# A change to a kernel

A Trainium2 kernel in raw Bass. Each change is traced through the code before it is run; then its result is given, and at the end why.

## The inputs

From the reference program:

~~~python
kernel_name = 'mk_seq_postln_d1_jaxref_r8_6f9bcb'
~~~

The reference program's inputs, by name, type and shape:

~~~text
L0_attn_x: float32 [4, 512, 256]
L0_attn_A_log: float32 [256, 16]
L0_attn_D: float32 [256]
L0_attn_W_x: float32 [96, 256]
L0_attn_W_dt: float32 [256, 64]
L0_attn_b_dt: float32 [256]
L0_ffn_router_w: float32 [256, 8]
L0_ffn_w1: float32 [8, 256, 1024]
L0_ffn_w2: float32 [8, 512, 256]
L0_ffn_w_gate: float32 [256, 1024]
L0_ffn_w_up: float32 [256, 1024]
L0_ffn_w_down: float32 [1024, 256]
~~~

## The kernel

This version passes the check below. Parts that the changes do not touch are left out, as marked.

~~~python
from contextlib import ExitStack
import numpy as np
import concourse.bass as bass
from concourse import mybir
P = 128
NB = 4
L = 512
T = NB * L
D = 256
DT = D // P
NS = 16
GC = P // NS
NG = D // GC
NQ = NG // 4
R = 64
XR = R + 2 * NS
TT = L // P
E = 8
INTER = 512
SI = 1024
NI = SI // P
# ... lines 22 to 27 stand in the diff
F32R = mybir.dt.float32r
BF16 = mybir.dt.bfloat16
I32 = mybir.dt.int32
# ... lines 31 to 33 left out
ds = bass.ds
PREP = ["dp", "z0", "z1", "B", "C"]
TURN = ["turn0", "turn1"]
GATES = [f"{w}{i}" for i in range(NI) for w in "gu"]
BANK = {"down0": 0, "dp": 1, "z0": 2, "z1": 1, "down1": 0, "turn0": 2, "turn1": 1, "B": 0, "back0": 1, "back1": 2,
# ... lines 39 to 44 stand in the diff
             14: ["logits", "C", "g0"], 15: ["u0"], 16: ["tokens", "g1"], 17: ["u1"], 18: ["g2"], 19: ["u2"],
# ... lines 46 to 59 stand in the diff
POOL_0 = {21: ["lo0", "lo1"]}
# ... lines 61 to 71 left out
LAST, REST = NB - 1, NB - 2
# ... lines 73 to 79 left out
def count_uses():
# ... lines 81 to 93 left out
    for m, name in AFTER:
        name, _, piece = name.partition(".")
        if name != "quad" and piece in ("", "0"):
            use(m, name, k)
# ... lines 98 to 114 stand in the diff
            size = int(np.prod(shape[1:])) * (2 if dt == BF16 else 4)
            if offset is None:
                offset = top[0]
                top[0] += (size + 31) // 32 * 32
            return nc.alloc_sbuf_tensor_at(name, shape, dt, offset=offset)
        def sem(name):
            return ctx.enter_context(nc.semaphore(name))
        pk = at("pack", [P, NPACK])
        def col(name, rows=P):
            o, n = COL[name]
            return pk[0:rows, o:o + n]
        ident = col("ident")
        rev, region = col("rev"), col("region")
        lower = at("lower", [P, 2, P], BF16)
        bn = at("bn", [P, TT, 6])
        mv = at("mv", [P, TT, 2])
        ve = at("ve", [P, TT])
        mhalf = at("mhalf", [P, TT])
# ... lines 133 to 140 stand in the diff
        key = at("key", [P, 2, TT, E])
# ... lines 142 to 148 left out
        ex = at("ex", [P, TT])
# ... lines 150 to 169 stand in the diff
        gh = at("gh", [P, 2, L])
        act_offset = top[0]
        act = at("act", [P, NI, L])
# ... lines 173 to 178 stand in the diff
        hl = [[None, None], [None, None]]
        bc = at("bc", [P, 2, 2, L], F32, epoch)
        rel = at("rel", [P, DT, L], F32, epoch + 8 * KB)
# ... lines 182 to 189 left out
        hc = at("hc", [P, 8, L], F32, epoch + 72 * KB)
        xT = at("xT", [P, DT, T], F32, epoch + 88 * KB)
        bx = at("bx", [P, 2, L], F32, epoch + 104 * KB)
# ... lines 193 to 199 stand in the diff
        assert end_scan <= nc.sbuf_usable_end, (end_scan, nc.sbuf_usable_end)
        w1_bytes = 2 * DT * 2 * INTER * 4
        w1_offset = epoch - E // 2 * w1_bytes
# ... lines 203 to 216 stand in the diff
        fin_bn = at("fin_bn", [P, NB * TT, 6])
        fin_mv = at("fin_mv", [P, NB * TT, 2])
        fin_ve = at("fin_ve", [P, NB * TT])
        fin_rs = at("fin_rs", [P, NB * TT])
# ... lines 221 to 227 stand in the diff
        gate_p, up_p = [bank[0], bank[2]], [bank[1], bank[3]]
        xt_p, at_p, out_p = bank[4], bank[5], bank[6:8]
# ... lines 230 to 239 stand in the diff
        drained = [sem(f"work_drained{k}") for k in range(NWORK)]
# ... lines 241 to 256 left out
        stats = sem("stats")
# ... lines 258 to 264 stand in the diff
        rt_step = sem("rt_step")
        ent_ready = sem("ent_ready")
        scattered = sem("scattered")
# ... lines 268 to 280 stand in the diff
        xbT_ready = sem("xbT_ready")
# ... lines 282 to 288 left out
        ob_ready = sem("ob_ready")
        added = sem("added")
        fin_in = [sem(f"fin_in{k}") for k in range(NB)]
        fin_rstd = sem("fin_rstd")
        padded = sem("padded")
# ... lines 294 to 298 left out
        block = ctx.enter_context(nc.Block())
        bc_flat = bc[:, :, :, :].rearrange("p a s l -> p (a s l)")
        def geometry(n):
# ... lines 302 to 309 stand in the diff
            return shared_banks[k]
        def drain_of(eng, m, name):
            k, u = USES[m, name]
            eng.wait_ge(drained[k], u)
        def drained_by(instr, m, name):
            instr.then_inc(drained[USES[m, name][0]], 1)
        def alone(eng):
            eng.sem_inc(passed, 1)
# ... lines 318 to 327 left out
        def _(pe):
# ... lines 329 to 339 left out
            def prep(m, name):
                if name == "dp":
                    pe.wait_ge(x_in, 16 * (m + 1))
                    w = fill(m, name)
                    for k in range(DT):
                        mm = nc.tensor.matmul(w[0:XR, :], col("wp")[:, k * XR:(k + 1) * XR],
                                              xT[:, k, m * L:(m + 1) * L], start=(k == 0), stop=(k == DT - 1))
                elif name in ("z0", "z1"):
                    w = fill(m, name)
# ... lines 349 to 355 stand in the diff
                    mm = nc.tensor.matmul(w[:, :], col("bcsel")[R:XR, o:o + P], dps[R:XR, :], start=True, stop=True)
                filled_by(mm, m, name)
# ... lines 358 to 372 left out
            def post(m, name):
                if name in ("turn0", "turn1"):
# ... lines 375 to 378 left out
                    for t in range(2):
                        for dt in range(DT):
                            mm = nc.tensor.transpose(w[:, t * D + dt * P:t * D + (dt + 1) * P],
                                                     rT[:, dt, (2 * i + t) * P:(2 * i + t + 1) * P], ident)
                    filled_by(mm, m, name)
                elif name in ("back0", "back1"):
                    dt = int(name[4])
                    if dt == 0:
# ... lines 387 to 393 stand in the diff
                    w = fill(m, name)
                    terms = [(x, k) for x in (xhi, xlo) for k in range(DT)]
                    for i, (x, k) in enumerate(terms):
                        mm = nc.tensor.matmul(w[0:2 * E, :], rw[:, k, :, :].rearrange("p s e -> p (s e)"), x[:, k, :],
# ... lines 398 to 421 left out
                else:
# ... lines 423 to 426 left out
                    for k in range(piece % 2 * NI // 2, (piece % 2 + 1) * NI // 2):
                        if i == 0 and t == 0:
                            pe.wait_ge(gated_ready[k % 2], NI // 2 * m + k // 2 + 1)
                        mm = nc.tensor.matmul(w[:, t * D:(t + 1) * D],
                                              act[:, k, (2 * i + t) * P:(2 * i + t + 1) * P], wd[:, k, :],
                                              start=(k == 0), stop=(k == NI - 1))
# ... lines 433 to 439 stand in the diff
            for b in range(NB):
                if b == 1:
                    pe.wait_ge(const_ready, SETUP_ACT)
                    pe.wait_ge(dconst, SETUP_DVE)
# ... lines 444 to 525 left out
        def _(se):
            act_ = nc.scalar.activation
            def prep(m, name):
# ... lines 529 to 544 left out
                elif name in ("B", "C"):
# ... lines 546 to 548 left out
                    drained_by(act_(bc[:, m % 2, "BC".index(name), :], w[:, :], ACT.Copy), m, name)
                else:
# ... lines 551 to 554 left out
                    act_(hi[i][:, :, :], (rel, lnt)[i][:, :, :], ACT.Copy).then_inc(hi_ready, 1)
# ... lines 556 to 574 stand in the diff
                    act_(xhi[:, dt, :], w[:, :], ACT.Copy).then_inc(xhi_ready, 1)
                elif name == "logits":
                    w = filled(se, m, name)
                    drained_by(act_(lgt[:, :], w[0:2 * E, :], ACT.Copy), m, name)
                elif name == "ex":
                    se.wait_ge(picked, m + 1)
                    act_(ex[:, :], gap[:, :], ACT.Exp).then_inc(ex_ready, 1)
                else:
                    i = int(name[1:])
# ... lines 584 to 589 stand in the diff
                    drained_by(act_(th[:, i % 2, :], w[:, :], ACT.Tanh, scale=0.5), m, name)
# ... lines 591 to 599 stand in the diff
            for dt in range(DT):
                act_(lnt[:, dt, :], lnt[:, dt, :], ACT.Exp, scale=-1.0).then_inc((first["exp"], z_exp)[dt], 1)
            for dt in range(DT):
                se.wait_ge((first["exp"], z_exp)[dt], 1)
                act_(lnt[:, dt, :], lnt[:, dt, :], ACT.Ln, bias=1.0).then_inc((first["log"], z_log)[dt], 1)
# ... lines 605 to 622 left out
            def split(j):
                e, k = divmod(j, DT)
                if e < E // 2:
                    se.wait_ge(early_in[e], 16)
                    if e < 2:
                        se.wait_ge(drive_in, NG * NB)
                    else:
# ... lines 630 to 642 stand in the diff
                split(j)
            def rows(i):
                se.wait_ge(xt_full, i + 1)
                if i >= 2:
                    se.wait_ge(up_full, i - 1)
                act_(xbT[:, i % 2, 0, :, :].rearrange("p k t -> p (k t)"), xt_p[:, 0:D],
                     ACT.Copy).then_inc(xb_hi_ready, 1)
            def silu(i):
# ... lines 651 to 666 stand in the diff
                split(j)
            silu(0)
            for i in range(NBLK):
# ... lines 670 to 684 left out
        def _(ve_):
# ... lines 686 to 715 left out
            def post(m, name):
# ... lines 717 to 745 left out
                elif name in ("first", "second"):
# ... lines 747 to 755 left out
                    if k == 0:
                        link(nc.vector.scalar_tensor_tensor(
                            out=lg2[:, :, :], in0=oh[:, 0], scalar=-3e38, in1=lg[:, :, :],
                            op0=ALU.mult, op1=ALU.add))
                    else:
# ... lines 761 to 770 stand in the diff
                elif name == "ranks":
                    w = filled(ve_, m, name)
# ... lines 773 to 776 left out
                    drained_by(tt(out=rk[:, :, :], in0=w[:, 0:TT * E].rearrange("p (t e) -> p t e", e=E),
# ... lines 778 to 785 left out
                elif name[0] == "u":
                    i = int(name[1:])
                    drain_of(ve_, m, f"g{i}")
                    w = filled(ve_, m, name)
                    drained_by(nc.vector.scalar_tensor_tensor(out=act[:, i, :], in0=th[:, i % 2, :], scalar=1.0,
                                                              in1=w[:, :], op0=ALU.add, op1=ALU.mult), m, name)
                    if i % 2 and m < LAST:
                        gate(m, i)
                else:
# ... lines 795 to 804 stand in the diff
                   op=ALU.mult).then_inc(gated_ready[i % 2], 1)
# ... lines 806 to 812 stand in the diff
            tt(out=rw[:, :, 1, :], in0=col("rw").rearrange("p (k e) -> p k e", e=E),
               in1=rw[:, :, 0, :].bitcast(F32), op=ALU.subtract).then_inc(dconst, 1)
            ve_.wait_ge(x_in, 16)
            for dt in range(DT):
                ve_.wait_ge((first["log"], z_log)[dt], 1)
                tt(out=rel[:, dt, :], in0=rel[:, dt, :], in1=lnt[:, dt, :],
                   op=ALU.add).then_inc((first["delta"], delta_ready)[dt], 1)
# ... lines 820 to 829 left out
            for b in range(NB):
                if b == 1:
                    ve_.wait_ge(dconst, SETUP_DVE)
                for n in range(NG):
# ... lines 834 to 844 left out
                    if b == 0 and n in SHARED_DVE:
                        side, k = divmod(SHARED_DVE[n], DT)
                        ve_.wait_ge(const_ready, SCAN_ACT + SHARED_DVE[n] + 1)
                        tt(out=wg_lo[:, side, k, :], in0=wg_raw[:, side, k, :],
                           in1=wg_hi[:, side, k, :].bitcast(F32), op=ALU.subtract).then_inc(dconst, 1)
            def split(j):
# ... lines 851 to 866 stand in the diff
            post(REST, "down1")
            for name in ("tokens", "first", "second", "u0", "ex", "ranks", "rows"):
                post(LAST, name)
# ... lines 870 to 905 left out
            info_link(nc.vector.tensor_copy(info[:, 0, :], btc[:, 2, :]))
            nc.vector.tensor_scalar_add(info[:, 1, :], btc[:, 7, :], float(E * REGION)).then_inc(info_ready, 1)
            for i in range(2, NI):
# ... lines 909 to 915 stand in the diff
                ve_.wait_ge(xb_hi_ready, i + 1)
                at_ = xbT[:, i % 2, :, :, :].rearrange("p s k t -> p s (k t)")
                tt(out=at_[:, 1, :], in0=xt_p[:, 0:D], in1=at_[:, 0, :].bitcast(F32),
                   op=ALU.subtract).then_inc(xbT_ready, 1)
            def gated(i):
                ve_.wait_ge(sg_ready, i + 1)
# ... lines 922 to 927 stand in the diff
                if i >= 2:
                    ve_.wait_ge(out_full, i - 1)
                nc.vector.tensor_copy(aT[:, i % 2, :], at_p[:, :]).then_inc(aT_ready, 1)
# ... lines 931 to 959 left out
        def _(po):
            def rstd_of(lo_, hi_, done, k, buffers):
                r = slice(lo_, hi_)
                mv, ve, mhalf, rstd, nbias = buffers
                var, mean = mv[:, r, 1:2].squeeze(2), mv[:, r, 0:1].squeeze(2)
                alone(po)
                po.tensor_scalar(out=ve[:, r], in0=var, scalar1=EPS, scalar2=None, op0=ALU.add).then_inc(rs_step, 1)
                own = 1 if mv is fin_mv else 0
                po.wait_ge(rs_step, 2 * k + 1 + own)
                po.tensor_tensor(out=rstd[:, r], in0=ve[:, r], in1=mhalf[:, r], op=ALU.pow)
                po.tensor_scalar(out=nbias[:, r], in0=mean, scalar1=-1.0, scalar2=None,
                                 op0=ALU.mult).then_inc(rs_step, 1)
                po.wait_ge(rs_step, 2 * k + 2 + own)
                alone(po)
                po.tensor_tensor(out=nbias[:, r], in0=nbias[:, r], in1=rstd[:, r], op=ALU.mult).then_inc(done, 1)
            def prep(m, name):
                i = int(name[2])
                po.wait_ge(hi_ready, DT * m + i + 1)
                po.wait_ge(moved, 128 * m)
                alone(po)
# ... lines 980 to 989 stand in the diff
                    alone(po)
                    po.tensor_tensor(out=act[:, i, :], in0=act[:, i, :], in1=gh[:, i % 2, :],
# ... lines 992 to 1006 stand in the diff
                        drain_of(po, b, "C")
                    if NG * b + n >= 8:
                        po.wait_ge(y_quads, NQ * b + (n - 8) // 4 + 1)
                    alone(po)
                    po.tensor_tensor(out=hc[:, n % 8, :], in0=h[:, n % 4, :], in1=bc[:, b % 2, 1, :],
# ... lines 1012 to 1062 stand in the diff
                    alone(sp)
                for i in range(2):
                    sp.wait_ge(lo_ready, DT * m + i + 1)
                    alone(sp)
                    for side, src in ((0, hi[i]), (1, lo[i])):
                        for up_ in range(2):
                            to = slice(64 * (up_ ^ side), 64 * (up_ ^ side) + 64)
                            sp.dma_start(hl[i][m % 2][to, up_::2, :].bitcast(F32),
# ... lines 1071 to 1084 stand in the diff
                    for side, src in ((0, hi[i]), (1, lo[i])):
# ... lines 1086 to 1090 left out
            for b in range(1, NB):
# ... lines 1092 to 1114 stand in the diff
            for e in (3, 2, 1):
                load_early(e)
            sp.wait_ge(decay_in, NG * LAST)
# ... lines 1118 to 1164 stand in the diff
                             acc_d[b * L:(b + 1) * L, :].rearrange("(t p) d -> p t d", p=P)).then_inc(fin_in[b], 16)
# ... lines 1166 to 1173 left out
def kernel(**inputs):
# ... lines 1175 to 1177 left out
    w_x, w_dt = np.asarray(inputs["L0_attn_W_x"]), np.asarray(inputs["L0_attn_W_dt"])
# ... lines 1179 to 1181 left out
    parts = {
        "wp": tiles(w_x.T).reshape(P, -1),
        "bdt": np.asarray(inputs["L0_attn_b_dt"]).reshape(DT, P).T,
        "dpar": np.asarray(inputs["L0_attn_D"]).reshape(DT, P).T,
        "alog": a_log,
        "rw": tiles(np.asarray(inputs["L0_ffn_router_w"])).reshape(P, -1),
    }
    row = np.arange(P)
# ... lines 1190 to 1196 left out
    bcsel = np.zeros((P, 2, P), np.float32)
    for k in range(2):
# ... lines 1199 to 1226 stand in the diff
            for n, a in arrays.items()}
    out = nc.dram_tensor("out", (T, D), F32, kind="ExternalOutput").ap()
# ... lines 1229 to 1231 left out
~~~

## The check

Each version is built for the chip and then run in the instruction-level simulator with its race detector on. The run must end, and the outputs must be finite and agree with the reference within bounds. A version can fail by a data race, a semaphore race, a deadlock, NaN or inf, wrong values, a read of memory that it has not written, or a refusal by the build. The simulator fills memory that was never written with NaN and refuses most reads of bytes that still belong to an earlier tile.

## Change 1, to the kernel above

~~~diff
--- before.py
+++ after.py
@@ -22,6 +22,7 @@
 NBLK = (2 * T) // P + E - 1
 REGION = T
 NLIST = E * REGION + P
+ROW = D + 2
 TRASH = T
 EPS = 1e-5
 F32 = mybir.dt.float32
@@ -39,6 +40,7 @@
         "logits": 0, "C": 1, "g0": 2, "u0": 0, "tokens": 1, "g1": 2, "u1": 0, "g2": 1, "u2": 2, "ranks": 0,
         "g3": 1, "u3": 2, "g4": 0, "u4": 1, "g5": 2, "u5": 0, "g6": 1, "u6": 2, "g7": 0, "u7": 1}
 NWORK = 7
+NRAW = 4
 LATE = ["down0.2", "down0.3", "down0", "down1"] + [f"down1.{k}" for k in range(4)]
 TENSOR_AT = {0: ["down0.2", "dp"], 1: ["down0.3", "z0"], 2: ["z1"], 3: ["down1.0"],
              4: ["turn0", "turn1", "down1.1"], 5: ["down1.2"], 6: ["down1.3"], 10: ["B"], 11: ["back0", "back1"],
@@ -46,14 +48,14 @@
              20: ["ranks", "g3"], 21: ["u3"], 22: ["g4"], 23: ["u4"], 24: ["g5"], 25: ["u5"], 26: ["g6"],
              27: ["u6"], 28: ["g7"], 29: ["u7"], 30: ["down0.0"], 31: ["down0.1"]}
 SCALAR_AT = {1: ["dp"], 2: ["z0"], 3: ["z1"], 4: ["log"], 8: ["hi0"], 9: ["turn0", "turn1"], 10: ["hi1"], 11: ["B"],
-             12: ["back0", "back1"], 15: ["logits", "g0"], 16: ["C"], 17: ["g1"], 19: ["g2"], 20: ["ex"], 21: ["g3"],
+             12: ["back0", "back1"], 13: ["twin"], 15: ["logits", "g0"], 16: ["C"], 17: ["g1"], 19: ["g2"], 20: ["ex"], 21: ["g3"],
              23: ["g4"], 25: ["g5"], 27: ["g6"], 29: ["g7"]}
 VECTOR_AT = {3: ["down0"], 4: ["turn0", "turn1"], 6: ["delta"], 7: ["down1"], 8: ["dx"], 12: ["back0", "back1"],
              16: ["u0"], 17: ["tokens", "first"], 18: ["u1", "second"], 20: ["u2", "ex"], 21: ["ranks", "rows"],
              22: ["u3"], 24: ["u4"], 26: ["u5"], 28: ["u6"], 30: ["u7"]}
-POOL_AT = {5: ["turn0", "turn1"], 10: ["lo0"], 12: ["lo1"], 17: ["g0"], 21: ["g2"], 22: ["scatter0"],
+POOL_AT = {5: ["rstd"], 10: ["lo0"], 12: ["lo1"], 17: ["g0"], 19: ["tok"], 21: ["g2"], 22: ["scatter0"],
            23: ["scatter1"], 24: ["scatter2"], 25: ["g4"], 26: ["scatter3"], 27: ["scatter4"], 28: ["scatter5"],
-           29: ["g6"], 30: ["scatter6"], 31: ["scatter7"]}
+           29: ["g6", "scatter6"], 30: ["scatter7"]}
 TENSOR_0 = {10: ["dp"], 11: ["z0", "z1"], 17: ["B"], 20: ["C"]}
 SCALAR_0 = {10: ["dp"], 11: ["z0", "z1"], 15: ["log"], 18: ["B", "hi0"], 20: ["hi1"], 21: ["C"]}
 VECTOR_0 = {15: ["delta"], 17: ["dx"]}
@@ -98,17 +100,16 @@
             k = (k + 1) % NWORK
     return uses, held
 USES, HELD = count_uses()
-SCAN_ACT, SETUP_ACT, SCAN_DVE, SETUP_DVE = 4, 8, 6, 10
+SCAN_ACT, SETUP_ACT, SCAN_DVE, SETUP_DVE = 4, 8, 5, 9
 PACK = [("wp", DT * XR), ("bcsel", 2 * P), ("bdt", DT), ("dpar", DT), ("alog", NG), ("ysel", 4 * 32),
-        ("ident", P), ("lower", 2 * P), ("rw", DT * E), ("rev", E), ("region", E), ("expert", E), ("block", NBLK)]
+        ("ident", P), ("rw", DT * E), ("rev", E), ("region", E), ("expert", E), ("block", NBLK)]
 COL = {}
 for _name, _n in PACK:
     COL[_name] = (sum(n for _, n in COL.values()) if COL else 0, _n)
 NPACK = sum(n for _, n in PACK)
 def program(nc, A, out):
-    xn_d = nc.dram_tensor("xn_rows", [T + P, D], F32).ap()
     acc_d = nc.dram_tensor("acc_rows", [T + P, D], F32).ap()
-    list_d = nc.dram_tensor("slot_list", [NLIST, 2], I32).ap()
+    slot_d = nc.dram_tensor("slots", [NLIST, ROW], F32).ap()
     with ExitStack() as ctx:
         top = [(nc.sbuf_base + 63) // 64 * 64]
         def at(name, shape, dt=F32, offset=None):
@@ -133,8 +134,8 @@
         rstd = at("rstd", [P, TT])
         nbias = at("nbias", [P, TT])
         offs = at("offs", [P, T // P + 1, E])
-        lst_rows = at("lst_rows", [P, 4, 2], I32)
-        lst = at("lst", [P, 4, 2], I32)
+        lst = at("lst", [P, 8, 2])
+        tok = at("tok", [P, NB, TT], I32)
         lg = at("lg", [P, TT, E])
         lg2 = at("lg2", [P, TT, E])
         eq = at("eq", [P, 2, TT, E])
@@ -150,20 +151,21 @@
         den = at("den", [P, TT])
         posf = at("posf", [P, 2, TT])
         pos = at("pos", [P, NB, 2, TT], I32)
-        ent = at("ent", [P, NB, 2, TT, 2], I32)
         rw = at("rw", [P, DT, 2, E], F32R)
         cnt = at("cnt", [1, 5, E])
         cnti = at("cnti", [1, 2, E], I32)
         btw_offset = top[0]
-        btw = at("btw", [1, NBLK, E])
-        btc = at("btc", [1, 8, NBLK])
-        info = at("info", [1, 2, NBLK], I32)
+        btw = at("btw", [1, NBLK, E], F32, btw_offset)
+        btc = at("btc", [1, 8, NBLK], F32, btw_offset + 1248)
+        info = at("info", [1, 2, NBLK], I32, btw_offset + 2496)
         lgt = at("lgt", [2 * E, L], F32, btw_offset)
+        top[0] = btw_offset + 2816
         rT_offset = top[0]
         rT = at("rT", [P, DT, L])
-        xn4 = at("xn4", [P, TT, D])
         xhi = at("xhi", [P, DT, L], F32R)
         xlo = at("xlo", [P, DT, L], F32R)
+        xe_offset = top[0]
+        xe = at("xe", [P, 2, TT, ROW])
         wd = at("wd", [P, NI, D])
         th_offset = top[0]
         th = at("th", [P, 2, L])
@@ -173,6 +175,8 @@
         wg_hi = at("wg_hi", [P, 2, DT, SI], F32R)
         wg_lo = at("wg_lo", [P, 2, DT, SI], F32R)
         sel_raw = at("sel_raw", [P, 8, P], F32, th_offset)
+        lower_raw = at("lower_raw", [P, 2, P], F32, th_offset + 4096)
+        empty = at("empty", [P, ROW], F32, th_offset + 6144)
         wg_raw = at("wg_raw", [P, 2, DT, SI], F32, act_offset)
         epoch = top[0]
         KB = 1024
@@ -193,7 +197,6 @@
         sel = at("sel", [P, 8, P], F32R, epoch + 108 * KB)
         top[0] = epoch + 112 * KB
         dps = at("dps", [XR, L])
-        wdt = at("wdt", [R, D])
         aneg = at("aneg", [P, NG])
         dp1 = at("dp1", [P, DT])
         end_scan = top[0]
@@ -203,14 +206,13 @@
         assert w1_offset == th_offset - NI * D * 4
         w1 = at("w1", [P, E, 2, DT, 2 * INTER], F32R, w1_offset)
         w2 = at("w2", [P, E, INTER // P, D], F32, epoch + 64 * KB)
-        w1_raw = at("w1_raw", [P, 3, 2 * INTER], F32, epoch + 96 * KB)
-        sg = at("sg", [P, 2, INTER], F32, epoch + 108 * KB)
-        ab = at("ab", [P, 2, INTER], F32, epoch + 112 * KB)
-        assert epoch + 116 * KB <= nc.sbuf_usable_end
-        ob = at("ob", [P, 2, D], F32, rT_offset)
-        xb = at("xb", [P, 4, D], F32, rT_offset + 4 * KB)
-        xbT = at("xbT", [P, 2, 2, DT, P], F32R, rT_offset + 8 * KB)
-        aT = at("aT", [P, 2, INTER], F32, rT_offset + 12 * KB)
+        w1_raw = at("w1_raw", [P, NRAW, 2 * INTER], F32, epoch + 96 * KB)
+        sg = at("sg", [P, 2, INTER], F32, epoch + 96 * KB)
+        ab = at("ab", [P, 2, INTER], F32, epoch + 100 * KB)
+        xb = at("xb", [P, 4, D], F32, rT_offset)
+        xbT = at("xbT", [P, 2, 2, DT, P], F32R, rT_offset + 4 * KB)
+        aT = at("aT", [P, 2, INTER], F32, rT_offset + 8 * KB)
+        ob = at("ob", [P, 2, D], F32, xe_offset)
         top[0] = w1_offset
         fin = at("fin", [P, NB, TT, D])
         fin_o = at("fin_o", [P, NB, TT, D])
@@ -221,7 +223,6 @@
         fin_nb = at("fin_nb", [P, NB * TT])
         fin_half = at("fin_half", [P, NB * TT])
         assert top[0] <= w1_offset + E * w1_bytes
-        xn_last = nc.alloc_sbuf_tensor_at("xn_last", [P, TT, D], F32, offset=rT_offset)
         bank = [ctx.enter_context(nc.psum_tensor(f"bank{k}", [P, L], F32)) for k in range(8)]
         da, dxp, yp, work = bank[0:2], bank[2:4], bank[4], bank[5:8]
         shared_banks = [*work, *da, *dxp]
@@ -230,10 +231,13 @@
         packed = sem("packed")
         x_in = sem("x_in")
         sel_in = sem("sel_in")
-        wdt_in = sem("wdt_in")
         shared_in = sem("shared_in")
         down_in = sem("down_in")
-        ent_in = sem("ent_in")
+        tok_in = sem("tok_in")
+        lower_in = sem("lower_in")
+        empty_in = sem("empty_in")
+        twin_ready = sem("twin_ready")
+        tok_ready = sem("tok_ready")
         const_ready = sem("const_ready")
         dconst = sem("dconst")
         full = [sem(f"work_full{k}") for k in range(NWORK)]
@@ -258,7 +262,6 @@
         bn_step = sem("bn_step")
         rs_step = sem("rs_step")
         rstd_ready = sem("rstd_ready")
-        xn_out = sem("xn_out")
         xhi_ready = sem("xhi_ready")
         picked = sem("picked")
         ex_ready = sem("ex_ready")
@@ -268,13 +271,12 @@
         gated_ready = [sem("gated_even_ready"), sem("gated_odd_ready")]
         sums_out = sem("sums_out")
         info_ready = sem("info_ready")
-        raw_in = [sem(f"raw_in{k}") for k in range(3)]
+        raw_in = [sem(f"raw_in{k}") for k in range(NRAW)]
         early_in = [sem(f"early_in{e}") for e in range(E // 2)]
         hi_split = sem("hi_split")
         lo_split = sem("lo_split")
         w2_in = sem("w2_in")
-        row_list_in = [sem(f"row_list_in{k}") for k in range(4)]
-        list_in = [sem(f"list_in{k}") for k in range(4)]
+        list_in = [sem(f"list_in{k}") for k in range(8)]
         rows_in = [sem(f"rows_in{k}") for k in range(4)]
         xt_full = sem("xt_full")
         xb_hi_ready = sem("xb_hi_ready")
@@ -302,8 +304,8 @@
             dt, s = divmod(n, NG // DT)
             q, k = s % 4, s // 4
             return dt, q, k, 2 * dt + q // 2, (q % 2) * 4 + k
-        def xn_of(m):
-            return xn_last if m == LAST else xn4
+        def xn_of(k):
+            return xe[:, k, :, 0:D]
         def filled(eng, m, name):
             k, u = USES[m, name]
             eng.wait_ge(full[k], u)
@@ -349,7 +351,7 @@
                     dt = int(name[1])
                     if dt == 0:
                         drain_of(pe, m, "dp")
-                    mm = nc.tensor.matmul(w[:, :], wdt[:, dt * P:(dt + 1) * P], dps[0:R, :], start=True, stop=True)
+                    mm = nc.tensor.matmul(w[:, :], col("bcsel")[0:R, dt * P:(dt + 1) * P], dps[0:R, :], start=True, stop=True)
                 else:
                     w = fill(m, name)
                     o = "BC".index(name) * P
@@ -387,7 +389,7 @@
                         drain_of(pe, m, "turn1")
                     w = fill(m, name)
                     for t in range(TT):
-                        mm = nc.tensor.transpose(w[:, t * P:(t + 1) * P], xn_of(m)[:, t, dt * P:(dt + 1) * P], ident)
+                        mm = nc.tensor.transpose(w[:, t * P:(t + 1) * P], xe[:, 0, t, dt * P:(dt + 1) * P], ident)
                     filled_by(mm, m, name)
                 elif name == "logits":
                     drain_of(pe, m, "back1")
@@ -433,7 +435,6 @@
                     if piece == 3:
                         filled_by(mm, m, name)
             pe.wait_ge(packed, 16)
-            pe.wait_ge(wdt_in, 16)
             for name in PREP:
                 prep(0, name)
             pe.wait_ge(const_ready, SCAN_ACT)
@@ -556,19 +557,22 @@
             def post(m, name):
                 if name in ("turn0", "turn1"):
                     i = int(name[4])
-                    se.wait_ge(rstd_ready, 2 * m + i + 1)
-                    if m == LAST:
-                        filled(se, m, "turn1")
-                    else:
-                        if i == 0:
-                            se.wait_ge(xn_out, 16 * (m + 1))
-                        if m > 0:
-                            drain_of(se, m - 1, f"down{i}")
+                    se.wait_ge(rstd_ready, m + 1)
+                    if m > 0:
+                        se.wait_ge(scattered, 128 * m)
                     w = filled(se, m, name)
                     for t in range(2):
-                        a = act_(xn_of(m)[:, 2 * i + t, :], w[:, t * D:(t + 1) * D], ACT.Identity,
+                        a = act_(xe[:, 0, 2 * i + t, 0:D], w[:, t * D:(t + 1) * D], ACT.Identity,
                                  bias=nbias[:, 2 * i + t:2 * i + t + 1], scale=rstd[:, 2 * i + t:2 * i + t + 1])
                     drained_by(a, m, name)
+                elif name == "twin":
+                    drain_of(se, m, "turn1")
+                    if m > 0:
+                        if m == LAST:
+                            se.wait_ge(sums_out, 16 * NB)
+                        else:
+                            drain_of(se, m - 1, "down1")
+                    act_(xn_of(1), xn_of(0), ACT.Copy).then_inc(twin_ready, 1)
                 elif name in ("back0", "back1"):
                     dt = int(name[4])
                     w = filled(se, m, name)
@@ -584,6 +588,8 @@
                     w = filled(se, m, name)
                     if i == 0:
                         se.wait_ge(sums_out, 16 * (m + 1))
+                        if m == 0:
+                            se.wait_ge(padded, 16 * 2)
                     if i >= 2:
                         se.wait_ge(gated_ready[i % 2], NI // 2 * m + i // 2)
                     act_(gh[:, i % 2, :], w[:, :], ACT.Copy, scale=0.5)
@@ -591,9 +597,10 @@
             se.wait_ge(packed, 16)
             act_(aneg[:, :], col("alog"), ACT.Exp).then_inc(const_ready, 1)
             act_(rw[:, :, 0, :], col("rw").rearrange("p (k e) -> p k e", e=E), ACT.Copy).then_inc(const_ready, 1)
-            act_(lower[:, :, :].rearrange("p k e -> p (k e)"), col("lower"), ACT.Copy).then_inc(const_ready, 1)
             se.wait_ge(sel_in, 16)
             act_(sel[:, :, :], sel_raw[:, :, :], ACT.Copy).then_inc(const_ready, 1)
+            se.wait_ge(lower_in, 16)
+            act_(lower[:, :, :], lower_raw[:, :, :], ACT.Copy).then_inc(const_ready, 1)
             for name in ("dp", "z0", "z1"):
                 prep(0, name)
             drain_of(se, 0, "z1")
@@ -630,13 +637,13 @@
                         se.wait_ge(hc_ready, NG * NB)
                     raw = w1[:, E - 1 - e, 1, k, :].bitcast(F32)
                 else:
-                    se.wait_ge(raw_in[(j - E) % 3], 16 * ((j - E) // 3 + 1))
+                    se.wait_ge(raw_in[(j - E) % NRAW], 16 * ((j - E) // NRAW + 1))
                     filled(se, LAST, "u7" if e < 6 else "down1")
-                    raw = w1_raw[:, (j - E) % 3, :]
+                    raw = w1_raw[:, (j - E) % NRAW, :]
                 act_(w1[:, E - 1 - e, 0, k, :], raw, ACT.Copy).then_inc(hi_split, 1)
             for j in range(E):
                 split(j)
-            for name in ("turn0", "turn1", "back0", "back1", "logits", "g0", "g1", "ex", "g2", "g3", "g4", "g5", "g6",
+            for name in ("turn0", "turn1", "back0", "back1", "logits", "g0", "twin", "g1", "ex", "g2", "g3", "g4", "g5", "g6",
                          "g7"):
                 post(LAST, name)
             for j in range(E, 12):
@@ -651,16 +658,18 @@
                 se.wait_ge(gate_full, i + 1)
                 if i >= 2:
                     se.wait_ge(ab_ready, i - 1)
+                else:
+                    se.wait_ge(lo_split, E + NRAW + 1)
                 act_(sg[:, i % 2, :], gate_p[i % 2][:, :], ACT.Silu).then_inc(sg_ready, 1)
             def scale(i):
                 se.wait_ge(out_full, i + 1)
-                se.wait_ge(list_in[i % 4], 16 * (i // 4 + 1))
+                se.wait_ge(list_in[i % 8], 16 * (i // 8 + 1))
                 if i >= 2:
                     se.wait_ge(added, 16 * (i - 1))
                 if i == 0:
                     se.wait_ge(sums_out, 16 * (NB + 1))
                 act_(ob[:, i % 2, :], out_p[i % 2][:, 0:D], ACT.Copy,
-                     scale=lst[:, i % 4, 1:2].bitcast(F32)).then_inc(ob_ready, 1)
+                     scale=lst[:, i % 8, 1:2]).then_inc(ob_ready, 1)
             rows(0)
             rows(1)
             for j in range(12, DT * E):
@@ -761,10 +770,10 @@
                         link(tt(out=gap[:, :], in0=mx[:, 1, :], in1=mx[:, 0, :], op=ALU.subtract))
                         tt(out=oh_b[:, :, :], in0=oh[:, 0], in1=oh[:, 1], op=ALU.add).then_inc(picked, 1)
                 elif name == "ex":
-                    score = [ent[:, m, k, :, 1:2].bitcast(F32).squeeze(2) for k in range(2)]
+                    score = [xe[:, k, :, D + 1:D + 2].squeeze(2) for k in range(2)]
                     ve_.wait_ge(ex_ready, m + 1)
-                    if m == 0:
-                        ve_.wait_ge(ent_in, 16)
+                    if m > 0:
+                        ve_.wait_ge(scattered, 128 * m)
                     link(nc.vector.tensor_scalar_add(den[:, :], ex[:, :], 1.0))
                     link(nc.vector.reciprocal(score[0], den[:, :]))
                     link(tt(out=score[1], in0=ex[:, :], in1=score[0], op=ALU.mult))
@@ -795,10 +804,12 @@
                     i = int(name[4])
                     in_place = m >= REST
                     if in_place:
-                        ve_.wait_ge(xn_out, 16 * (m + 2))
+                        ve_.wait_ge(scattered, 128 * (m + 1))
                     w = filled(ve_, m, name)
-                    x4 = xn_of(m)[:, 2 * i:2 * i + 2, :].rearrange("p t d -> p (t d)")
-                    drained_by(tt(out=x4 if in_place else gh[:, i, :], in0=w[:, :], in1=x4, op=ALU.add), m, name)
+                    two = w[:, :].rearrange("p (t d) -> p t d", d=D)
+                    sums = gh[:, i, :].rearrange("p (t d) -> p t d", d=D)
+                    x4 = xe[:, 1, 2 * i:2 * i + 2, 0:D]
+                    drained_by(tt(out=x4 if in_place else sums, in0=two, in1=x4, op=ALU.add), m, name)
             def gate(m, i):
                 drain_of(ve_, m, f"u{i}")
                 tt(out=act[:, i, :], in0=act[:, i, :], in1=gh[:, i % 2, :],
@@ -806,7 +817,6 @@
             nc.vector.memset(mhalf[:, :], -0.5).then_inc(dconst, 1)
             ve_.wait_ge(packed, 16)
             nc.vector.tensor_copy(offs[:, 0, :], region).then_inc(dconst, 1)
-            nc.vector.memset(xn4[:, 0, :], 0.0).then_inc(dconst, 1)
             nc.vector.tensor_scalar_add(dp1[:, :], col("dpar"), 1.0).then_inc(dconst, 1)
             ve_.wait_ge(const_ready, 2)
             nc.vector.tensor_scalar_mul(aneg[:, :], aneg[:, :], -1.0).then_inc(dconst, 1)
@@ -851,16 +861,16 @@
                 e, k = divmod(j, DT)
                 ve_.wait_ge(hi_split, j + 1)
                 at_ = w1[:, E - 1 - e, :, k, :]
-                raw = at_[:, 1, :].bitcast(F32) if e < E // 2 else w1_raw[:, (j - E) % 3, :]
+                raw = at_[:, 1, :].bitcast(F32) if e < E // 2 else w1_raw[:, (j - E) % NRAW, :]
                 tt(out=at_[:, 1, :], in0=raw, in1=at_[:, 0, :].bitcast(F32), op=ALU.subtract).then_inc(lo_split, 1)
             split(0)
             split(1)
             take_y(LAST, 1)
-            split(2)
-            post(REST, "down0")
             post(LAST, "turn0")
             post(LAST, "turn1")
-            for j in range(3, 8):
+            post(REST, "down0")
+            ve_.wait_ge(rstd_ready, NB)
+            for j in range(2, 5):
                 split(j)
             for name in ("back0", "back1"):
                 post(LAST, name)
@@ -909,7 +919,7 @@
                 post(LAST, f"u{i}")
                 if i in DVE_GATED:
                     gate(LAST, i)
-            for j in range(E, 12):
+            for j in range(5, 12):
                 split(j)
             post(LAST, "down0")
             def rows_lo(i):
@@ -922,6 +932,8 @@
                 ve_.wait_ge(up_full, i + 1)
                 if i >= 2:
                     ve_.wait_ge(at_full, i - 1)
+                else:
+                    ve_.wait_ge(lo_split, E + NRAW + 2)
                 tt(out=ab[:, i % 2, :], in0=up_p[i % 2][:, :], in1=sg[:, i % 2, :], op=ALU.mult).then_inc(ab_ready, 1)
             def turned(i):
                 ve_.wait_ge(at_full, i + 1)
@@ -980,10 +992,16 @@
                 po.tensor_tensor(out=lo[i][:, :, :], in0=(rel, lnt)[i][:, :, :], in1=hi[i][:, :, :].bitcast(F32),
                                  op=ALU.subtract).then_inc(lo_ready, 1)
             def post(m, name):
-                if name in ("turn0", "turn1"):
-                    i = int(name[4])
-                    po.wait_ge(stats, 2 * m + i + 1)
-                    rstd_of(2 * i, 2 * i + 2, rstd_ready, 2 * m + i, (mv, ve, mhalf, rstd, nbias))
+                if name == "rstd":
+                    po.wait_ge(stats, 2 * (m + 1))
+                    if m > 0:
+                        drain_of(po, m - 1, "turn1")
+                    rstd_of(0, TT, rstd_ready, m, (mv, ve, mhalf, rstd, nbias))
+                elif name == "tok":
+                    if m > 0:
+                        po.wait_ge(scattered, 128 * m)
+                    po.tensor_copy(xe[:, :, :, D:D + 1].squeeze(3).bitcast(I32),
+                                   tok[:, m, :].unsqueeze(1).to_broadcast([P, 2, TT])).then_inc(tok_ready, 1)
                 elif name[0] == "g":
                     i = int(name[1:])
                     drain_of(po, m, f"u{i}")
@@ -992,15 +1010,20 @@
                                      op=ALU.mult).then_inc(gated_ready[i % 2], 1)
                 else:
                     k, t = divmod(int(name[7:]), TT)
+                    if k + t == 0:
+                        po.wait_ge(tok_ready, m + 1)
+                    if k == 1:
+                        po.wait_ge(twin_ready, m + 1)
                     po.wait_ge(ent_ready, m + 1)
                     alone(po)
-                    po.indirect_dma_start(out=list_d, in_=ent[:, m, k, t, :], in_offset=None,
+                    po.indirect_dma_start(out=slot_d, in_=xe[:, k, t, :], in_offset=None,
                                           out_offset=bass.IndirectOffsetOnAxis(ap=pos[:, m, k, t:t + 1], axis=0)
                                           ).then_inc(scattered, 16)
-            po.wait_ge(dconst, 3)
+            po.wait_ge(dconst, 2)
             for b in range(NB):
                 if b == 1:
-                    po.wait_ge(padded, 16)
+                    po.wait_ge(padded, 16 * 2)
+                    po.wait_ge(tok_in, 16)
                 for n in range(NG):
                     po.wait_ge(scanned, NG * b + n + 1)
                     if n == 0:
@@ -1012,51 +1035,37 @@
                                      op=ALU.mult).then_inc(hc_ready, 1)
                     for m, name in side_steps((POOL_0, POOL_AT), b, n):
                         (prep if name in PREP_STEPS else post)(m, name)
-            post(LAST, "turn0")
-            post(LAST, "turn1")
+            post(LAST, "rstd")
+            post(LAST, "tok")
             for j in range(2 * TT):
                 post(LAST, f"scatter{j}")
             for i in range(NI):
                 if i not in DVE_GATED:
                     post(LAST, f"g{i}")
-            def gather(i):
-                po.wait_ge(row_list_in[i % 4], 16 * (i // 4 + 1))
-                if i >= 4:
-                    po.wait_ge(xt_full, i - 3)
-                alone(po)
-                po.indirect_dma_start(out=xb[:, i % 4, :], out_offset=None, in_=xn_d,
-                                      in_offset=bass.IndirectOffsetOnAxis(ap=lst_rows[:, i % 4, 0:1], axis=0)
-                                      ).then_inc(rows_in[i % 4], 16)
             def add(i):
                 po.wait_ge(ob_ready, i + 1)
                 if i >= 1:
                     po.wait_ge(added, 16 * i)
                 alone(po)
                 po.indirect_dma_start(out=acc_d, in_=ob[:, i % 2, :], in_offset=None, compute_op=ALU.add,
-                                      out_offset=bass.IndirectOffsetOnAxis(ap=lst[:, i % 4, 0:1], axis=0)
+                                      out_offset=bass.IndirectOffsetOnAxis(ap=lst[:, i % 8, 0:1].bitcast(I32), axis=0)
                                       ).then_inc(added, 16)
-            po.wait_ge(xn_out, 16 * (NB + 1))
-            po.wait_ge(sums_out, 16 * NB)
-            for c in range(4):
-                gather(c)
             po.wait_ge(sums_out, 16 * (NB + 1))
-            for i in range(NBLK):
-                if i + 4 < NBLK:
-                    gather(i + 4)
-                if i >= 1:
-                    add(i - 1)
+            for i in range(NBLK - 1):
+                add(i)
             add(NBLK - 1)
             po.memset(fin_half[:, :], -0.5).then_inc(rs_step, 1)
             for b in range(NB):
                 po.wait_ge(stats, 2 * NB + b + 1)
-                rstd_of(b * TT, (b + 1) * TT, fin_rstd, 2 * NB + b, (fin_mv, fin_ve, fin_half, fin_rs, fin_nb))
+                rstd_of(b * TT, (b + 1) * TT, fin_rstd, NB + b, (fin_mv, fin_ve, fin_half, fin_rs, fin_nb))
         @block.sync
         def _(sp):
             sp.dma_start(pk[:, :], A["pack"]).then_inc(packed, 16)
             sp.dma_start(xT[:, :, 0:L], A["xT"][:, :, 0:L]).then_inc(x_in, 16)
-            sp.dma_start(wdt[:, :], A["wdt"]).then_inc(wdt_in, 16)
             sp.dma_start(sel_raw[:, :, :], A["sel"]).then_inc(sel_in, 16)
-            sp.dma_start(ent[:, :, :, :, :], A["ent"]).then_inc(ent_in, 16)
+            sp.dma_start(lower_raw[:, :, :], A["lower"]).then_inc(lower_in, 16)
+            sp.dma_start(tok[:, :, :], A["tok"]).then_inc(tok_in, 16)
+            sp.dma_start(empty[:, :], A["empty"]).then_inc(empty_in, 16)
             def moves(m):
                 if m >= 2:
                     sp.wait_ge(drive_in, NG * (m - 1))
@@ -1071,14 +1080,11 @@
                                          src[64 * up_:64 * up_ + 64, :, :].bitcast(F32)).then_inc(moved, 16)
             def rows_of(table, m):
                 return table[m * L:(m + 1) * L, :].rearrange("(t p) d -> p t d", p=P)
-            def store(m, name):
-                dst = rows_of((xn_d, acc_d)[name == "down1"], m)
-                src = xn_of(m)[:, :, :]
-                if name == "down1" and m < REST:
-                    src = gh[:, :, :].rearrange("p i (t d) -> p (i t) d", d=D)
-                drain_of(sp, m, name)
+            def store(m):
+                src = gh[:, :, :].rearrange("p i (t d) -> p (i t) d", d=D) if m < REST else xn_of(1)
+                drain_of(sp, m, "down1")
                 alone(sp)
-                sp.dma_start(dst, src).then_inc((xn_out, sums_out)[name == "down1"], 16)
+                sp.dma_start(rows_of(acc_d, m), src).then_inc(sums_out, 16)
             for dt in range(DT):
                 for i in range(2):
                     sp.wait_ge((first["lo"], lo_ready)[dt], i + 1)
@@ -1092,23 +1098,26 @@
                 sp.wait_ge(x_in, 16 * b)
                 sp.dma_start(xT[:, :, b * L:(b + 1) * L], A["xT"][:, :, b * L:(b + 1) * L]).then_inc(x_in, 16)
             sp.dma_start(wg_raw[:, :, :, :], A["wgu"]).then_inc(shared_in, 16)
-            sp.dma_start(list_d, A["list"]).then_inc(padded, 16)
-            sp.wait_ge(dconst, 3)
-            sp.dma_start(xn_d[T:T + P, :], xn4[:, 0, :]).then_inc(xn_out, 16)
-            sp.dma_start(acc_d[T:T + P, :], xn4[:, 0, :]).then_inc(sums_out, 16)
+            def pad(lo_, hi_):
+                dst = slot_d[lo_ * P:hi_ * P, :].rearrange("(r p) w -> p r w", p=P)
+                src = empty[:, :].unsqueeze(1).to_broadcast([P, hi_ - lo_, ROW])
+                sp.dma_start(dst, src).then_inc(padded, 16)
+            sp.wait_ge(empty_in, 16)
+            sp.dma_start(acc_d[T:T + P, :], empty[:, 0:D]).then_inc(sums_out, 16)
+            pad(0, NLIST // P // 2)
             sp.dma_start(wd[:, :, :], A["wd"]).then_inc(down_in, 16)
             moves(1)
-            store(0, "turn1")
+            pad(NLIST // P // 2, NLIST // P)
             moves(2)
-            store(0, "down1")
-            store(1, "turn1")
+            store(0)
             moves(3)
             def load_early(e):
                 sp.dma_start(w1[:, E - 1 - e, 1, :, :].bitcast(F32), A["w1"][:, e, :, :]).then_inc(early_in[e], 16)
             def load_piece(j):
-                if j >= E + 3:
-                    sp.wait_ge(lo_split, j - 2)
-                sp.dma_start(w1_raw[:, (j - E) % 3, :], A["w1"][:, j // DT, j % DT, :]).then_inc(raw_in[(j - E) % 3], 16)
+                if j >= E + NRAW:
+                    sp.wait_ge(lo_split, j - NRAW + 1)
+                sp.dma_start(w1_raw[:, (j - E) % NRAW, :],
+                             A["w1"][:, j // DT, j % DT, :]).then_inc(raw_in[(j - E) % NRAW], 16)
             def load_w2(lo_, hi_):
                 sp.dma_start(w2[:, lo_:hi_, :, :], A["w2"][:, lo_:hi_, :, :]).then_inc(w2_in, 16)
             sp.wait_ge(moved, 128 * NB)
@@ -1118,47 +1127,35 @@
             sp.wait_ge(drive_in, NG * LAST)
             load_early(0)
             load_w2(0, 2)
-            store(1, "down1")
-            store(2, "turn1")
+            store(1)
             sp.wait_ge(y_taken, DT * NB - 1)
             load_w2(6, 8)
             sp.wait_ge(y_taken, DT * NB)
-            for j in range(E, E + 3):
+            for j in range(E, E + NRAW):
                 load_piece(j)
             sp.wait_ge(y_quads, NQ * NB)
             load_w2(2, 6)
-            store(LAST, "turn1")
-            store(REST, "down1")
+            store(REST)
             def list_row(i):
                 return sp.value_load(info[0:1, 1, i:i + 1], min_val=0, max_val=NLIST - P)
-            def fetch_rows(i):
-                row = list_row(i)
-                if i >= 4:
-                    sp.wait_ge(rows_in[i % 4], 16 * (i // 4))
-                    alone(sp)
-                sp.dma_start(lst_rows[:, i % 4, :], list_d[ds(row, P), :]).then_inc(row_list_in[i % 4], 16)
             def fetch(i):
                 row = list_row(i)
                 if i >= 4:
-                    sp.wait_ge(added, 16 * (i - 3))
-                    alone(sp)
-                sp.dma_start(lst[:, i % 4, :], list_d[ds(row, P), :]).then_inc(list_in[i % 4], 16)
+                    sp.wait_ge(xt_full, i - 3)
+                if i >= 8:
+                    sp.wait_ge(added, 16 * (i - 7))
+                alone(sp)
+                sp.dma_start(xb[:, i % 4, :], slot_d[ds(row, P), 0:D]).then_inc(rows_in[i % 4], 16)
+                sp.dma_start(lst[:, i % 8, :], slot_d[ds(row, P), D:ROW]).then_inc(list_in[i % 8], 16)
             sp.wait_ge(info_ready, 1)
             sp.wait_ge(scattered, 128 * NB)
-            for c in range(4):
-                fetch_rows(c)
-            for j in range(E + 3, E + 7):
+            for i in range(4):
+                fetch(i)
+            for j in range(E + NRAW, 2 * E):
                 load_piece(j)
-            store(LAST, "down1")
-            load_piece(E + 7)
-            for c in range(4):
-                fetch(c)
-            fetch_rows(4)
-            for i in range(NBLK):
-                if i + 5 < NBLK:
-                    fetch_rows(i + 5)
-                if i >= 1 and i + 3 < NBLK:
-                    fetch(i + 3)
+            store(LAST)
+            for i in range(4, NBLK):
+                fetch(i)
             sp.wait_ge(added, 16 * NBLK)
             for b in range(NB):
                 sp.dma_start(fin[:, b, :, :],
@@ -1199,28 +1196,27 @@
         for i in range(NS):
             bcsel[R + NS * k + i, k, state == i] = 1
     parts["bcsel"] = bcsel.reshape(P, -1)
+    parts["bcsel"][0:R, :] = w_dt.T
     parts["ysel"] = ysel.reshape(P, -1)
     parts["ident"] = np.eye(P, dtype=np.float32)
-    parts["lower"] = np.concatenate([np.triu(np.ones((P, P), np.float32), 1), np.ones((P, P), np.float32)], axis=1)
     for name, v in (("rev", E - np.arange(E)), ("region", REGION * np.arange(E)), ("expert", np.arange(E)),
                     ("block", np.arange(NBLK))):
         parts[name] = np.tile(v.astype(np.float32), (P, 1))
-    slots = np.zeros((NLIST, 2), np.int32)
-    slots[:, 0] = TRASH + np.arange(NLIST) % P
-    ent = np.zeros((P, NB, 2, TT, 2), np.int32)
-    ent[..., 0] = (row[:, None] + P * np.arange(T // P)[None, :]).reshape(P, NB, 1, TT)
+    empty = np.zeros((P, ROW), np.int32)
+    empty[:, D] = TRASH + row
+    lower = np.stack([np.triu(np.ones((P, P), np.float32), 1), np.ones((P, P), np.float32)], axis=1)
     arrays = {
         "pack": np.ascontiguousarray(np.concatenate([parts[n] for n, _ in PACK], axis=1)),
         "xT": tiles(x.reshape(T, D).T),
-        "wdt": np.ascontiguousarray(w_dt.T),
         "sel": sel,
         "wgu": np.ascontiguousarray(np.stack([tiles(np.asarray(inputs["L0_ffn_w_gate"])),
                                               tiles(np.asarray(inputs["L0_ffn_w_up"]))], axis=1)),
         "wd": tiles(np.asarray(inputs["L0_ffn_w_down"])),
         "w1": np.ascontiguousarray(np.asarray(inputs["L0_ffn_w1"]).reshape(E, DT, P, 2 * INTER).transpose(2, 0, 1, 3)),
         "w2": np.ascontiguousarray(np.asarray(inputs["L0_ffn_w2"]).reshape(E, INTER // P, P, D).transpose(2, 0, 1, 3)),
-        "ent": ent,
-        "list": slots,
+        "lower": np.ascontiguousarray(lower),
+        "tok": (row[:, None, None] + P * np.arange(T // P).reshape(1, NB, TT)).astype(np.int32),
+        "empty": empty.view(np.float32),
     }
     nc = _bacc.Bacc("TRN2", target_bir_lowering=False, num_devices=1)
     args = {n: nc.dram_tensor(f"in_{n}", a.shape, mybir.dt.from_np(a.dtype), kind="ExternalInput").ap()
~~~

### Trace

1. Hunks in order.
- Constants: ROW=258, NRAW=4. Schedules add ACT "twin" at 13, Pool "rstd" at 5 and "tok" at 19, and move scatter6/7 to 29/30.
- SCAN_DVE/SETUP_DVE drop by one. PACK loses "lower". xn_d and list_d become slot_d [NLIST, ROW].
- Buffers: lst has 8 slots, tok is new, ent and xn4 go, xe [P,2,TT,258] comes. lower_raw and empty lie over gh. w1_raw has 4 slots, with sg/ab over slots 0 and 1. xb, xbT, aT, ob move. wdt and xn_last go.
- Semaphores: tok_in, lower_in, empty_in, twin_ready, tok_ready arrive; xn_out, wdt_in, ent_in, row_list_in leave.
- PE reads W_dt from bcsel rows 0:64 and transposes xe[:,0].
- ACT: turn, twin, g0, splits, silu and scale waits.
- DVE: ex, down, the tail order, the gated wait.
- Pool: rstd, tok, scatters of whole rows; gathers removed.
- SP: pads, stores, one fetch. Host: bcsel, empty, tok, lower.

2. Setup counts. DVE increments dconst for mhalf, offs, dp1, aneg, rw: 5 = SCAN_DVE, plus four shared low parts = 9. Pool waits `dconst, 2`, covering mhalf. ACT gives aneg, rw, sel, lower = 4 = SCAN_ACT. DVE's `const_ready, 2` still means aneg and rw.

3. W_dt in bcsel: `parts["bcsel"][0:R, :] = w_dt.T` is [64,256]. The z matmul takes rows 0:R and columns dt*P. The B/C matmul takes rows R:XR, which the assignment leaves alone. Both come with `packed`.

4. Overlays at th. sel_raw is bytes 0-4095, lower_raw 4096-5119 (gh half 0), empty 6144-7175 (gh half 1); wg_raw starts at 8192. Can g0 or g1 of m=0 overwrite `empty` during a pad? At i==0 ACT waits sums_out 16 (the trash-row store) and `padded, 16 * 2`. That closes it. lower_raw is read far earlier by ACT, and the PE and DVE chain to g0 follows.

5. Padding. NLIST/128 = 129, so pads cover 64 and 65 groups. Column D gets TRASH+p, the rest zero. Pool waits padded 32 at b==1, before any scatter. The second pad follows moves(1), whose lo_ready values come from block 0 of Pool, so Pool's wait at block 1 does not form a cycle.

6. rstd counts. One call per m, k=m, two rs_step each: waits 1,2 for k=0 and 7,8 for k=3. The fin_half memset makes 9; k=NB waits 2*4+1+1=10 after the add. Right. ACT waits rstd_ready m+1. Rewriting rstd/nbias waits on turn1 of m-1, whose ACT reader finishes last. DVE's turn reads of both banks precede `stats` and hence ACT's reads, so no bank meets two engines.

7. xe[:,0]. ACT writes it for m after `scattered, 128 * m`; eight scatters at 16 give 128. PE's transposes of m-1 are before the routing that leads to ent_ready and those scatters. Ordered.

8. xe[:,1]. twin(1) waits drain of down1(0): PE fills at step 6, DVE drains at 7, twin is at 13. The down steps of m=0,1 only read it into gh. For m=2 down is in place after scattered 384; store(REST) sends it; twin(3) waits sums_out 64, which is trash + stores 0, 1, 2. For m=3 down waits scattered 512. Does DVE's down see twin? It follows g1 on ACT, and DVE's u1 waits on g1. Ordered.

9. Column writes. tok(m) waits scattered 128*m and marks tok_ready; the indices are below 2^24, so a copy is exact. The scores wait for the same count. Scatter0 waits tok_ready, scatter k=1 waits twin_ready, all wait ent_ready. Every one of the 258 columns is written before its scatter, in disjoint columns from twin.

10. Tail cycle? DVE now runs turn0, turn1 of LAST before down0 of REST. PE rotates seven banks there, so a held down0 need not block turn0; PE's omitted tail limits this check. down0 waits scattered 384, from block 3 of Pool, before rstd(LAST). rstd_ready reaches 4 from stats 8. ACT g0 waits sums_out 64; SP reaches store(REST) after loads with no wait on g0, and DVE's down1(REST) follows back1, before tokens. No cycle in printed lines.

11. Raw pieces. Slots 96-112 KB: pieces 8..11 load after y_taken 8, when sel and bx have no later scan user. Piece 12 waits lo_split 9, piece 15 waits 12: the split of the same slot, four earlier. sg on slot 0 waits lo_split 13 (piece 12 read), ab on slot 1 waits 14 (piece 13 read). ACT's own splits precede silu(0). DVE's final splits are in left-out lines, so their order against gated(0) cannot be read.

12. Fetch. i=4 waits xt_full 1, i=7 waits 4; i=8 waits xt_full 5 and added 16; i=38 waits xt_full 35 and added 496. xb i%4 and lst i%8 are free then. list_in wait 16*(i//8+1): i=8 gives 32, and its increment follows added 16, so no early meeting. SP reads slot_d after scattered 512. store(LAST) stands before fetch(4), with rows 0..3 already available. The index is bitcast to I32 and the scale is F32.

13. Overlay of expert buffers. rT, xhi, xlo hold 12 KB; xb, xbT, aT fit at 0, 4, 8 KB. The LAST readers of each precede the first write of the buffer laid over it. ob covers 2 KB of xe[:,0]; its first write waits sums_out 80, which implies down1(LAST) and scattered 512.

14. Space. Before epoch: -1024 (pack), +64 (tok), -256 (ent), +4160 (xe), lst and lst_rows cancel: +2944. wdt takes off 1024 after it. Printed buffers to btw: 3296+512+96+32+128+544+64+64+256+256+256+576 = 6080; +2816 = 8896; +12288+8256+65536 = 94976 = epoch without the left-out ones. End of scan: +114688+2048+128+32 = 211872. Against 208 KiB = 212992 that leaves 1120 for seven left-out lines and the base; these cannot be summed. The w1 assertion holds: wd 8192+th 4096+gh 4096+act 16384+two 16384 = 65536. The btw block keeps its 2816 bytes.

15. Weighing. No printed line gives a race or a wrong count. What remains is the tight space sum and the unseen tails of PE and DVE. The riskiest new access is the shared xe[:,1] at LAST, closed by `se.wait_ge(sums_out, 16 * NB)`. The forecast is a pass.

Verdict before the run: it passes the check (chance of passing: 79 in 100).

### Result

The version passed the check. It also gave the right result on a Trainium2 chip.

## Why change 1 passed

A near version produced NaN or inf:

~~~text
NonfiniteError: slots has 28928 nan elements, 88.28125%
~~~

From that version to this one (the hunks that bear on the fault; 6 others are left out):

~~~diff
--- before.py
+++ after.py
@@ -177,4 +177,5 @@
         sel_raw = at("sel_raw", [P, 8, P], F32, th_offset)
         lower_raw = at("lower_raw", [P, 2, P], F32, th_offset + 4096)
+        empty = at("empty", [P, ROW], F32, th_offset + 6144)
         wg_raw = at("wg_raw", [P, 2, DT, SI], F32, act_offset)
         epoch = top[0]
@@ -598,8 +602,4 @@
             se.wait_ge(lower_in, 16)
             act_(lower[:, :, :], lower_raw[:, :, :], ACT.Copy).then_inc(const_ready, 1)
-            for e in range(E):
-                se.dma_start(slot_d[e * REGION:(e + 1) * REGION, D:ROW], A["list"][e * REGION:(e + 1) * REGION, :]
-                             ).then_inc(padded, 16)
-            se.dma_start(slot_d[E * REGION:NLIST, D:ROW], A["list"][E * REGION:NLIST, :]).then_inc(padded, 16)
             for name in ("dp", "z0", "z1"):
                 prep(0, name)
@@ -1019,8 +1020,8 @@
                                           out_offset=bass.IndirectOffsetOnAxis(ap=pos[:, m, k, t:t + 1], axis=0)
                                           ).then_inc(scattered, 16)
-            po.wait_ge(dconst, 3)
+            po.wait_ge(dconst, 2)
             for b in range(NB):
                 if b == 1:
-                    po.wait_ge(padded, 16 * (E + 1))
+                    po.wait_ge(padded, 16 * 2)
                     po.wait_ge(tok_in, 16)
                 for n in range(NG):
@@ -1065,4 +1066,5 @@
             sp.dma_start(lower_raw[:, :, :], A["lower"]).then_inc(lower_in, 16)
             sp.dma_start(tok[:, :, :], A["tok"]).then_inc(tok_in, 16)
+            sp.dma_start(empty[:, :], A["empty"]).then_inc(empty_in, 16)
             def moves(m):
                 if m >= 2:
@@ -1097,8 +1099,14 @@
                 sp.dma_start(xT[:, :, b * L:(b + 1) * L], A["xT"][:, :, b * L:(b + 1) * L]).then_inc(x_in, 16)
             sp.dma_start(wg_raw[:, :, :, :], A["wgu"]).then_inc(shared_in, 16)
-            sp.wait_ge(dconst, 3)
-            sp.dma_start(acc_d[T:T + P, :], xe[:, 0, 0, 0:D]).then_inc(sums_out, 16)
+            def pad(lo_, hi_):
+                dst = slot_d[lo_ * P:hi_ * P, :].rearrange("(r p) w -> p r w", p=P)
+                src = empty[:, :].unsqueeze(1).to_broadcast([P, hi_ - lo_, ROW])
+                sp.dma_start(dst, src).then_inc(padded, 16)
+            sp.wait_ge(empty_in, 16)
+            sp.dma_start(acc_d[T:T + P, :], empty[:, 0:D]).then_inc(sums_out, 16)
+            pad(0, NLIST // P // 2)
             sp.dma_start(wd[:, :, :], A["wd"]).then_inc(down_in, 16)
             moves(1)
+            pad(NLIST // P // 2, NLIST // P)
             moves(2)
             store(0)
@@ -1195,6 +1203,6 @@
                     ("block", np.arange(NBLK))):
         parts[name] = np.tile(v.astype(np.float32), (P, 1))
-    slots = np.zeros((NLIST, 2), np.int32)
-    slots[:, 0] = TRASH + np.arange(NLIST) % P
+    empty = np.zeros((P, ROW), np.int32)
+    empty[:, D] = TRASH + row
     lower = np.stack([np.triu(np.ones((P, P), np.float32), 1), np.ones((P, P), np.float32)], axis=1)
     arrays = {
@@ -1209,5 +1217,5 @@
         "lower": np.ascontiguousarray(lower),
         "tok": (row[:, None, None] + P * np.arange(T // P).reshape(1, NB, TT)).astype(np.int32),
-        "list": slots.view(np.float32),
+        "empty": empty.view(np.float32),
     }
     nc = _bacc.Bacc("TRN2", target_bir_lowering=False, num_devices=1)
~~~

The result holds because every byte of `slot_d` that a block can load has been written. `fetch` loads 128 consecutive rows, `slot_d[ds(row, P), 0:D]`, but the scatters fill only the slots given to tokens, so an expert's last block, or a spare one, reaches rows no scatter touched. The two `pad` DMAs write those rows across all 258 columns: `rearrange("(r p) w -> p r w", p=P)` with `src` from `empty` covers 64 + 65 = 129 groups, 129 × 128 = 16512 = NLIST. Pool's `po.wait_ge(padded, 16 * 2)` stands before its first scatter.

The near version filled only `D:ROW`, from `A["list"]` on the ACT queue. Columns 0 to 255 of an unused slot stayed unwritten, and by the check's rule they held NaN. The message fits a 128 × 256 load: 32768 elements, and 28928 = 113 × 256, which is 88.28125%. So 113 rows were unused and 15 scattered; the load is likely a `fetch` into `xb`, since the message names only `slots`. The deciding rule comes from the check and the message: a never-written byte is NaN. What the unwritten rows would do on a chip was not run; their index column sends their results to trash rows.

The trace in hindsight. The forecast was right. Step 5 decided it: 129 groups, "Column D gets TRASH+p, the rest zero", so whole rows are filled. It did not say that `fetch` reads slots no scatter wrote, and step 15 put the main risk at `xe[:,1]` instead. One sentence of step 8 is false as written: `twin` does not follow `g1` on ACT. It stands before `g1` both in `SCALAR_AT` (13 against 17) and in the tail list. That order is the one the argument needs, since DVE's u1 waits on g1, so the conclusion of step 8 stands. Steps 10, 11 and 14 rested on left-out lines: the PE tail, DVE's last splits and seven left-out lines of allocations under 1120 bytes of room. The pass settles that the build finds the space and that the run ends; the order of DVE's last splits against `gated(0)` is settled only as far as the simulator and one right chip result show.

To carry over. When a change moves whole rows into a scattered DRAM table that is later read in fixed 128-row blocks, check that the padding writes every column the block read takes, not only the index and weight columns.
